# A change to a kernel

A Trainium2 kernel in raw Bass. Each change is traced through the code before it is run; then its result is given, and at the end why.

## The inputs

The reference program's inputs, by name, type and shape:

~~~text
x: float32 [8192, 128]
adj: float32 [8192, 8192]
L0_gnn_gcn_w: float32 [128, 128]
L0_gnn_gcn_b: float32 [128]
L0_gnn_ln_g: float32 [128]
L0_gnn_ln_b: float32 [128]
L0_gnn_w_in: float32 [128, 512]
L0_gnn_conv_w: float32 [256, 4]
L0_gnn_conv_b: float32 [256]
L0_gnn_w_xp: float32 [256, 40]
L0_gnn_w_dt: float32 [8, 256]
L0_gnn_b_dt: float32 [256]
L0_gnn_A_log: float32 [256, 16]
L0_gnn_D_skip: float32 [256]
L0_gnn_w_out: float32 [256, 128]
L0_ffn_W_ih: float32 [512, 128]
L0_ffn_W_hh: float32 [512, 128]
L0_ffn_b_ih: float32 [512]
L0_ffn_b_hh: float32 [512]
L0_ffn_W_lin: float32 [2, 128]
L0_ffn_b_lin: float32 [2]
L0_ffn_fw_att: float32 [1, 128]
L0_ffn_bw_att: float32 [1, 128]
~~~

## The kernel

This version passes the check below. Parts that the changes do not touch are left out, as marked.

~~~python
from contextlib import ExitStack
import numpy as np
import concourse.bass as bass
from concourse import mybir
N = 8192
D = 128
P = 128
CH = 512
NC = N // CH
BLK = N // P
PB = 4
PIECES = BLK // PB
# ... lines 13 to 15 left out
DIRECT = NC - 3
DI = 256
HV = DI // P
DS = 16
TAPS = 4
HALO = TAPS - 1
# ... lines 22 to 24 left out
SEG = 32
WARM = 32
NSEG = N // SEG
SPC = CH // SEG
HS = NSEG // 2
BG = 2
# ... lines 31 to 40 left out
VSIZE = dict(gcn_b=1, ln_g=1, ln_b=1, conv_b=HV, conv_w=HV * TAPS, b_dt=HV, d_skip=HV, fw=1, bw=1,
             a_log=HV * DS, w_lin=2, b_lin=2)
VOFF, _o = {}, 0
for _n, _s in VSIZE.items():
    VOFF[_n] = _o
    _o += _s
VTOT = _o
# ... lines 48 to 53 stand in the diff
POST_STEPS = sum(s[2] == "post" for s in SHARED)
def shared_index(step, k, pre, post):
    if isinstance(k, int):
        before = PRE_STEPS * (min(k, NC + 1) - 1) + POST_STEPS * max(0, k - 3)
    else:
        before = (PRE_STEPS + POST_STEPS) * k - (PRE_STEPS + 3 * POST_STEPS)
    names = [s[0] for s in SHARED if (pre and s[2] == "pre") or (post and s[2] == "post")]
    return before + names.index(step)
# ... lines 62 to 70 left out
def wait(eng, sem, value):
    if not (isinstance(value, int) and value <= 0):
        eng.wait_ge(sem, value)
# ... lines 74 to 83 left out
def build(nc, adj_t, x_rows, x_t, weights, vectors, lstm_bias, out_t):
# ... lines 85 to 88 left out
    xl_dram = nc.dram_tensor("xl_scratch", (NC, P, CH), F32, kind="Internal").ap()
    ctx = ExitStack()
    with ctx:
        def sb(name, shape, dt=F32):
            return ctx.enter_context(nc.sbuf_tensor(name, shape, dt))
        def sem(name):
            return ctx.enter_context(nc.semaphore(name))
        xh = sb("xh", [P, (SEG + 1) * NSEG])
        xn = xh[:, 0:N].rearrange("p (b d) -> p b d", d=D)
        hs = xh[:, :].rearrange("p (t s) -> p t s", s=NSEG)
        ring = sb("ring", [P, RING * PB * CH])
        xls = ring[:, :].rearrange("p (c t) -> p c t", c=NC)
# ... lines 101 to 105 left out
        ones_w = sb("ones_w", [P, P])
# ... lines 107 to 112 left out
        c_two = sb("c_two", [P, CH])
# ... lines 114 to 116 left out
        flag = sb("flag", [1, 1], I32)
        WORK = 29 * 1024 + 128
        work = sb("work", [P, WORK])
        at = [0]
        def carve(n):
            a = at[0]
            at[0] += n
            assert at[0] <= WORK, at[0]
            return work[:, a:a + n]
        def halves(ap):
            return ap.rearrange("p (h t) -> p h t", h=HV)
        W2 = HV * CH
# ... lines 129 to 151 stand in the diff
            return ap.rearrange("p h (t s) -> p h s t", s=SPC)
        sq_rows = work[:, 0:GB * D].rearrange("p (b d) -> p b d", d=D)
        stat = work[:, 4096:4096 + 4 * BLK].rearrange("p (k b) -> p k b", k=4)
# ... lines 155 to 162 stand in the diff
        c_st = tg_c[:, NSEG:2 * NSEG]
# ... lines 164 to 170 stand in the diff
        passes = carve(1)
        wlin = carve(P)
        tie = carve(1)
# ... lines 174 to 184 stand in the diff
            o = WOFF[name]
            return w_sb[:, o + lo:o + (WSIZE[name] if hi is None else hi)]
        def V(name, i=0):
            return v_sb[:, VOFF[name] + i:VOFF[name] + i + 1]
        bank = [ctx.enter_context(nc.psum_tensor(f"bank{i}", [P, CH], F32)) for i in range(8)]
        mixed, shared = bank[0], bank[2]
        da = [bank[1][:, :], bank[7][:, :]]
        y_bank = [bank[0], bank[6]]
        ident = xh[:, CH:CH + P]
        c_sb = [xh[:, (2 + i) * CH:(3 + i) * CH] for i in range(2)]
        b_bank = [bank[3], bank[4]]
# ... lines 196 to 208 stand in the diff
        c_row_in = [sem(f"c_row_in{i}") for i in range(2)]
        c_stored = sem("c_stored")
        row_sum, row_mean, row_centred, row_sq = sems("row_sum row_mean row_centred row_sq")
        row_var, row_ln, row_rstd, xn_ready = sems("row_var row_ln row_rstd xn_ready")
        adj_used, mixed_copied = sems("adj_used mixed_copied")
        shared_written, shared_read = sems("shared_written shared_read")
        squared, ln_ready, rstd_ready, h_ready = sems("squared ln_ready rstd_ready h_ready")
        cen_ready, pool_hc_done = sems("cen_ready pool_hc_done")
        halo_ready, tap_ready, tap_done, u_ready, sz_ready = sems("halo_ready tap_ready tap_done u_ready sz_ready")
        high_ready, r1_ready, mid_rounded, mid_ready, low_ready = sems("high_ready r1_ready mid_rounded mid_ready low_ready")
        pos_dt, exp_dt, one_dt, log_dt = sems("pos_dt exp_dt one_dt log_dt")
        less_dt = sem("less_dt")
        rem_dt, sum_dt, dt_ready, dtu_ready = sems("rem_dt sum_dt dt_ready dtu_ready")
        b_ready, c_ready, da_ready, dbu_done = sems("b_ready c_ready da_ready dbu_done")
        scan_done, state_saved, hc_done, y_added = sems("scan_done state_saved hc_done y_added")
        c_copied, y_summed, ident_ready = sems("c_copied y_summed ident_ready")
        skip_ready, y_skip, y_ready = sems("skip_ready y_skip y_ready")
        y_half_sum, y_half, last_hc = sems("y_half_sum y_half last_hc")
        x1_stored, psq_ready, prstd_ready = sems("x1_stored psq_ready prstd_ready")
        xl_ready, xl_stored, xls_in = sems("xl_ready xl_stored xls_in")
        lstm_init, guess_ready, gates_ready = sems("lstm_init guess_ready gates_ready")
        out_gate_ready, sg_ready, ig_fc_ready = sems("out_gate_ready sg_ready ig_fc_ready")
        cell_ready, tc_ready, hid_ready = sems("cell_ready tc_ready hid_ready")
        agree_ready, agree_sum, flag_ready = sems("agree_ready agree_sum flag_ready")
        flag_seen, check_step = sems("flag_seen check_step")
        logit_ready, wsel_ready, cum_ready, h2_ready = sems("logit_ready wsel_ready cum_ready h2_ready")
        a_ready, e_ready, fin_ready, inc_ready = sems("a_ready e_ready fin_ready inc_ready")
        total_ready, k_ready, x1_in, out_ready, out_done = sems("total_ready k_ready x1_in out_ready out_done")
# ... lines 237 to 251 left out
        def make_xl(eng, ops, k):
            eng.wait_ge(prstd_ready, k - 2)
            if isinstance(k, int) and k - 3 >= DIRECT:
                dest = xls[:, k - 3, :]
                eng.wait_ge(adj_used, PIECES * NC)
            else:
                dest = xlc
                wait(eng, xl_stored, 16 * (k - 3))
            ops.tensor_tensor(out=dest, in0=xd, in1=prs, op=ALU.mult).then_inc(xl_ready, 1)
            if isinstance(k, int) and k - 3 >= DIRECT:
                eng.wait_ge(xl_ready, k - 2)
                ops.memset(xls[0:1, k - 3, :], 1.0).then_inc(xl_one, 1)
        @block.sync
        def _(sp):
            def load_x(g):
                cols = slice(g * GB * D, (g + 1) * GB * D)
# ... lines 268 to 285 stand in the diff
                        if isinstance(k, int) and k == 0:
                            if j + 1 < XG:
                                load_x(j + 1)
                            if j == PIECES - 1:
# ... lines 290 to 295 stand in the diff
            sp.wait_ge(x1_stored, 16 * NC)
            sp.wait_ge(xl_ready, NC)
            sp.dma_start(x1_all, x1_dram.rearrange("c p t -> p c t")).then_inc(x1_in, 16)
            for i in range(NC):
                sp.wait_ge(out_ready, i + 1)
                sp.dma_start(out_t[i], final[:, i, :]).then_inc(out_done, 16)
            sp.wait_ge(out_done, 16 * NC)
        @block.tensor
        def _(pe):
            def fold_bias():
                pe.wait_ge(fold_ready, 6)
                pe.wait_ge(bias_loaded, 16)
                nc.tensor.matmul(shared[:, :], less_first[:, :], W("w_ih"), start=True, stop=False)
                nc.tensor.matmul(shared[:, :], first_row[:, :], bias_rows, start=False, stop=True).then_inc(folded, 1)
                pe.wait_ge(w_ih_ready, 1)
            def step(k, par, adj, pre, scan, post):
                if isinstance(k, int) and k == 1:
                    pe.wait_ge(consts_in, 32)
                    pe.wait_ge(consts_ready, 1)
# ... lines 315 to 317 left out
                def shared_step(name, k=k, pre=pre, post=post):
                    i = shared_index(name, k, pre, post)
                    wait(pe, shared_read, i)
# ... lines 321 to 329 left out
                    elif name in ("xc0", "xc1", "z0", "z1"):
                        b = ("xc0", "xc1", "z0", "z1").index(name)
                        pe.wait_ge(h_ready, k)
                        ins = [(W("w_in", b * P, (b + 1) * P), ht)]
                    elif name == "dbc":
                        pe.wait_ge(u_ready, k)
                        out = shared[0:XPW, :]
                        ins = [(W("w_xp", h * XPW, (h + 1) * XPW), u[1 - par][:, h, :]) for h in range(HV)]
                    elif name in ("dt0", "dt1"):
                        h = int(name[2])
# ... lines 340 to 345 stand in the diff
                    elif name == "pcen":
                        ins = [(cen_w[:, :], x1c)]
                    else:
                        pe.wait_ge(psq_ready, k - 2)
                        ins = [(mean_w[:, :], psq)]
                    for n, (a, b) in enumerate(ins):
                        if name == "out" and k == NC + 2:
                            pe.wait_ge(y_half, n + 1)
                        last = nc.tensor.matmul(out, a, b, start=(n == 0), stop=(n == len(ins) - 1))
                    last.then_inc(shared_written, 1)
# ... lines 356 to 358 left out
                def spread_c(n):
# ... lines 360 to 366 left out
                    elif n >= 2:
                        wait(pe, hc_done, hc_count(cs, n - 2, False))
# ... lines 369 to 371 left out
                def spread_b(s):
                    if s < DS - 2 and scan:
                        wait(pe, dbu_done, DS * cs + (s + 1))
                        spread(b_bank, b_ready, s + 2, s)
                    if s >= DS - 2 and pre:
# ... lines 377 to 382 left out
                        wait(pe, dbu_done, DS * (k - 1) + (n - 1))
# ... lines 384 to 388 left out
                def state_sum(n, c):
# ... lines 390 to 395 left out
                    else:
                        wait_hc(pe, c, n)
                    for h in range(HV):
# ... lines 399 to 404 stand in the diff
                        if now is not None and slot == now + part and (pre if stage == "pre" else post):
                            if name != "pvar" or not pvar_late(k):
                                shared_step(name)
                if pvar_late(k - 1):
                    shared_step("pvar", k - 1, True, True)
                for s in range(16):
                    if scan and not drains(k) and s >= 1:
                        spread_c(s - 1)
                    if drains(k):
# ... lines 414 to 419 stand in the diff
                            wait(pe, mixed_copied, k)
                        r = s % RING
                        if not scan:
                            if isinstance(k, int) and k == 0 and s * PB % GB == 0:
                                pe.wait_ge(xn_ready, s * PB // GB + 1)
                        pe.wait_ge(adj_in[r], 16 * (PIECES // RING) * k + 16 * (s // RING + 1))
                        for b in range(PB):
                            if b == PB // 2:
                                mid_slot(s)
                            j = s * PB + b
                            a = ring[:, (r * PB + b) * CH:(r * PB + b + 1) * CH]
                            last = nc.tensor.matmul(mixed[:, :], xn[:, j, :], a, start=(j == 0), stop=(j == BLK - 1))
# ... lines 432 to 437 stand in the diff
                            state_sum(s - 2, cs)
                if scan and not drains(k):
                    spread_c(DS - 1)
            iterations(step)
# ... lines 442 to 448 stand in the diff
            pe.reg_mov(go_on, 1)
            def inputs(t, b):
                return xls[:, b * (NC // 2):(b + 1) * (NC // 2), bass.ds(t * SPC, SPC)]
            def input_part(t, tau_par, b, alone=False):
                for q in range(3):
                    last = nc.tensor.matmul(cell_gates[b][tau_par][:, q * HS:(q + 1) * HS], W("w_ih", q * D, (q + 1) * D),
# ... lines 455 to 474 stand in the diff
            def two_steps(t, done, first, last_pair, from_zero=False, earlier=None):
# ... lines 476 to 482 stand in the diff
                            input_part(t + e + 1, 1 - e, b)
            def run_steps(begin, done, from_zero=False, earlier=None):
                two_steps(begin, done, True, False, from_zero, earlier)
# ... lines 486 to 496 stand in the diff
            pe.wait_ge(guess_ready, 1)
            with pe.While(lambda: pe.snap(go_on)):
                pn = pe.snap(pass_no)
                run_steps(0, 2 * SEG * pn + 2 * WARM, earlier=SEG * pn)
# ... lines 501 to 507 stand in the diff
                pe.sem_inc(flag_seen, 1)
                pe.reg_load(go_on, flag[0:1, 0:1])
                pe.reg_add(pass_no, pass_no, 1)
        @block.scalar
        def _(act):
            act.dma_start(bias_rows, lstm_bias).then_inc(bias_loaded, 16)
            act.preload_act_table_set(LN_EXP)
            act.wait_ge(consts_ready, 1)
            for g in range(XG):
# ... lines 517 to 522 left out
                nc.scalar.activation(stat[:, 2, blk], stat[:, 1, blk], ACT.Ln,
                                     bias=eps[:, :], scale=1.0 / D).then_inc(row_ln, 1)
# ... lines 525 to 529 left out
            nc.scalar.activation(a_neg[:, :], v_sb[:, o:o + HV * DS], ACT.Exp).then_inc(init_done, 1)
            def step(k, par, adj, pre, scan, post):
                cs, q = k - 2, 1 - par
                def written(name):
                    act.wait_ge(shared_written, shared_index(name, k, pre, post) + 1)
                def pre_part(s):
                    if s == 0:
                        written("gcn")
                        nc.scalar.activation(ht, shared[:, :], ACT.Relu, bias=V("gcn_b")).then_inc(shared_read, 1)
                    if s == 1:
                        written("cen")
                        nc.scalar.activation(sq, shared[:, :], ACT.Square).then_inc(squared, 1)
                        nc.scalar.activation(ht, shared[:, :], ACT.Copy).then_inc(shared_read, 1)
                    if s == 2:
                        written("var")
                        wait(act, xl_ready, k - 3)
                        nc.scalar.activation(rs, shared[:, :], ACT.Ln, bias=eps[:, :]).then_inc(ln_ready, 1)
                        act.wait_ge(ln_ready, k)
                        nc.scalar.activation(shared[:, :], rs, ACT.Exp, scale=-0.5).then_inc(rstd_ready, 1)
                    if s == 3:
                        act.wait_ge(shared_read, shared_index("var", k, pre, post) + 1)
                        nc.scalar.activation(ht, ht, ACT.Identity, bias=V("ln_b"), scale=V("ln_g")).then_inc(h_ready, 1)
                    def tap(i, dest):
                        for h in range(HV):
                            if i == 0:
                                last = nc.scalar.activation(dest[:, h, :], xc[q][:, h, i:i + CH], ACT.Identity,
                                                            bias=V("conv_b", h), scale=V("conv_w", h * TAPS + i))
                            else:
                                last = nc.scalar.activation(dest[:, h, :], xc[q][:, h, i:i + CH], ACT.Copy,
# ... lines 559 to 592 left out
                    if s == 10:
                        for h in range(HV):
                            written(f"dt{h}")
                            nc.scalar.activation(wa[:, h, :], shared[:, :], ACT.Relu, bias=V("b_dt", h)).then_inc(pos_dt, 1)
                            nc.scalar.activation(wb[:, h, :], shared[:, :], ACT.Abs, bias=V("b_dt", h)).then_inc(shared_read, 1)
                    if s == 11:
                        act.wait_ge(shared_read, shared_index("dt1", k, pre, post) + 1)
# ... lines 600 to 606 left out
                    if s == 12:
                        act.wait_ge(r1_ready, k)
                        nc.scalar.activation(bc_mid[:, :], r1[0:PARTS * BC, :], ACT.Copy).then_inc(mid_rounded, 1)
                        act.wait_ge(mid_rounded, k)
                        nc.scalar.activation(bc_parts[q][BC:2 * BC, :], bc_mid[BC:2 * BC, :], ACT.Copy).then_inc(mid_ready, 1)
                def post_part(s):
                    if s == 0:
                        for h in range(HV):
                            last = nc.scalar.activation(yv[:, h, :], u[q][:, h, :], ACT.Copy, scale=V("d_skip", h))
                        last.then_inc(skip_ready, 1)
                    if s == 13:
                        act.wait_ge(shared_read, shared_index("out", k, pre, post) + 1)
                        act.dma_start(x1_dram[k - 3], x1c).then_inc(x1_stored, 16)
                        wait(act, xl_ready, k - 3)
                        written("pcen")
                        nc.scalar.activation(psq, shared[:, :], ACT.Square).then_inc(psq_ready, 1)
                        nc.scalar.activation(xd, shared[:, :], ACT.Copy).then_inc(shared_read, 1)
                    if s == 14 and not pvar_late(k):
                        post_deviation(k, pre, post)
                def post_deviation(k, pre, post, parts=(0, 1)):
                    i = shared_index("pvar", k, pre, post)
                    if 0 in parts:
                        act.wait_ge(shared_written, i + 1)
                        nc.scalar.activation(prs, shared[:, :], ACT.Ln, bias=eps[:, :]).then_inc(shared_read, 1)
                    if 1 in parts:
                        act.wait_ge(shared_read, i + 1)
                        nc.scalar.activation(prs, prs, ACT.Exp, scale=-0.5).then_inc(prstd_ready, 1)
                def copy_c(n):
                    act.wait_ge(c_ready, c_spreads(cs, n))
# ... lines 636 to 641 stand in the diff
                    act.wait_ge(c_stored, 16 * (cs + 1))
                    wait(act, pool_hc_done, hc_count(cs, n, True) - 2)
                    act.dma_start(c_rows[b], c_dram[cs, n:n + 1, :].broadcast_to([P, CH])).then_inc(c_row_in[b], 16)
                def save_state(c, n):
                    act.wait_ge(scan_done, HV * DS * c + HV * (n + 1))
                    nc.scalar.activation(hstate[:, HV * n:HV * n + HV], hb[n % 2][:, :, CH - 1],
                                         ACT.Copy).then_inc(state_saved, 1)
                for s in range(16):
                    if scan and s >= 1 and drains(k):
                        copy_c(s - 1)
                    if pre and s == 0:
                        act.wait_ge(adj_used, PIECES * k)
                        nc.scalar.activation(m1, mixed[:, :], ACT.Copy).then_inc(mixed_copied, 1)
                    if k == 1 and s == 0:
                        act.wait_ge(folded, 1)
                        nc.scalar.activation(W("w_ih"), shared[:, :], ACT.Copy).then_inc(w_ih_ready, 1)
                    if s == 0 and pvar_late(k - 1):
                        post_deviation(k - 1, True, True, (0,))
                    if scan:
                        if s == 0:
                            act.wait_ge(dt_ready, cs + 1)
                        for h in range(HV):
                            wait(act, scan_done, HV * DS * cs + (HV * (s - 1) + h + 1))
                            nc.scalar.activation(da[h], dt[par][:, h, :], ACT.Exp,
                                                 scale=a_neg[:, h * DS + s:h * DS + s + 1]).then_inc(da_ready, 1)
                        if s > 0:
# ... lines 668 to 673 stand in the diff
                        load_c(C_LOAD[s])
                    if pre:
# ... lines 676 to 681 stand in the diff
            act.preload_act_table_set("sigmoid_and_others")
            act.wait_ge(lstm_init, 2)
            pass_no = act.alloc_register("act_pass")
# ... lines 685 to 691 stand in the diff
                    nc.scalar.activation(tg_c_half[:, b, 0, :], g[:, 2 * HS:3 * HS], ACT.Tanh)
# ... lines 693 to 716 stand in the diff
                act.sem_inc(flag_seen, 1)
                act.reg_load(go_on, flag[0:1, 0:1])
                act.reg_add(pass_no, pass_no, 1)
        @block.gpsimd
        def _(pool):
            nc.gpsimd.memset(cen_w[:, :], -1.0 / D).then_inc(cen_ready, 1)
            pool.wait_ge(cen_ready, 1)
            nc.gpsimd.affine_select(out=cen_w[:, :], in_=cen_w[:, :], compare_op=ALU.not_equal, fill=1.0 - 1.0 / D, base=0,
# ... lines 725 to 743 left out
            def step(k, par, adj, pre, scan, post):
                cs, q = k - 2, 1 - par
                def add_tap(s):
                    i = s - 4
                    pool.wait_ge(tap_ready, TAPS * (k - 1) + (i + 1))
                    if i > 1:
                        pool.wait_ge(tap_done, HALO * (k - 1) + (i - 1))
# ... lines 751 to 776 left out
                def make_dtu():
                    pool.wait_ge(dt_ready, k)
                    nc.gpsimd.tensor_tensor(out=dtu[q], in0=dt[q], in1=u[q], op=ALU.mult).then_inc(dtu_ready, 1)
                def post_part(s):
                    if s == 0 and not drains(k):
                        pool.wait_ge(y_added, (DS - 1) * (k - 2))
                        pool.wait_ge(skip_ready, k - 2)
                        nc.gpsimd.tensor_tensor(out=yv, in0=yv, in1=acc, op=ALU.add).then_inc(y_skip, 1)
# ... lines 785 to 787 left out
                def gate_y():
                    pool.wait_ge(y_skip, k - 2)
                    pool.wait_ge(sz_ready, k - 2)
                    nc.gpsimd.tensor_tensor(out=by_step(yp), in0=by_token(yv), in1=by_token(sz[q]), op=ALU.mult).then_inc(y_ready, 1)
# ... lines 792 to 799 left out
                def make_hc(n):
# ... lines 801 to 803 left out
                    else:
# ... lines 805 to 807 left out
                        c = c_rows[b]
                    pool.wait_ge(scan_done, HV * DS * cs + HV * (n + 1))
                    if drains(k):
                        if n < 2:
                            pool.wait_ge(y_added, (DS - 1) * (NC - 2))
                        wait(pool, y_summed, DS * (cs - (NC - 2)) + (n - 1))
                    elif n >= 2:
                        pool.wait_ge(y_added, (DS - 1) * cs + max(n - 2, 1))
                    else:
# ... lines 817 to 825 stand in the diff
                    pool.wait_ge(ident_ready, 1)
                    nc.gpsimd.affine_select(out=ident, in_=ident, compare_op=ALU.not_equal, fill=1.0, base=0,
                                            pattern=[[-1, P]], channel_multiplier=1).then_inc(ident_ready, 1)
                if drains(k) and pvar_late(k - 1):
                    make_xl(pool, nc.gpsimd, k - 1)
                for s in range(16):
                    if post and s == 0:
# ... lines 833 to 839 left out
                    if post and drains(k) and k < NC + 2 and s == (2 if k == NC else 3):
                        gate_y()
                    if pre and drains(k) and planned(k, s, "pre") == 13:
# ... lines 843 to 848 left out
                    if pre and not drains(k) and s == 13:
# ... lines 850 to 854 left out
                if post and drains(k) and k < NC + 2:
# ... lines 856 to 863 left out
            with pool.While(lambda: pool.snap(go_on)):
                pn = pool.snap(pass_no)
# ... lines 866 to 876 left out
        def _(dve):
# ... lines 878 to 913 left out
            def step(k, par, adj, pre, scan, post):
# ... lines 915 to 930 left out
                def finish_y():
# ... lines 932 to 935 left out
                    else:
                        dve.wait_ge(y_summed, DS * (k - NC))
                        for h in range(HV):
                            last = nc.vector.tensor_tensor(out=yv[:, h, :], in0=yv[:, h, :], in1=y_bank[h][:, :], op=ALU.add)
# ... lines 940 to 987 left out
                for s in range(16):
# ... lines 989 to 998 left out
                    for h in range(HV):
                        dve.wait_ge(da_ready, HV * DS * cs + (HV * s + h + 1))
                        if h == 0:
                            dve.wait_ge(dbu_done, DS * cs + s + 1)
                            wait(dve, state_saved, DS * cs + (s - 1))
                            wait_hc(dve, cs, s - 2)
                        nc.vector.tensor_tensor_scan(hb[s % 2][:, h, :], da[h], dbu[s % 2][:, h, :],
                                                     hstate[:, HV * s + h:HV * s + h + 1],
                                                     ALU.mult, ALU.add).then_inc(scan_done, 1)
# ... lines 1008 to 1019 left out
            def cell_step(t, done, between=None):
                for b in range(2):
                    seg = slice(b * HS, (b + 1) * HS)
                    dve.wait_ge(sg_ready, done + b + 1)
                    nc.vector.tensor_tensor(out=ig_fc[b].rearrange("p (k s) -> p k s", k=2),
                                            in0=sg[b][:, 0:2 * HS].rearrange("p (k s) -> p k s", k=2),
                                            in1=tg_c_half[:, b], op=ALU.mult).then_inc(ig_fc_ready, 1)
                    dve.wait_ge(ig_fc_ready, done + b + 1)
                    nc.vector.tensor_tensor(out=c_st[:, seg], in0=ig_fc[b][:, 0:HS], in1=ig_fc[b][:, HS:2 * HS],
                                            op=ALU.add).then_inc(cell_ready, 1)
                    if between is not None:
                        between[2 * b]()
                    dve.wait_ge(tc_ready, done + b + 1)
                    nc.vector.tensor_tensor(out=hs[:, t + 1, seg], in0=sg[b][:, 2 * HS:3 * HS], in1=tc[b],
                                            op=ALU.mult).then_inc(hid_ready, 1)
                    if between is not None:
                        between[2 * b + 1]()
            with dve.Fori(SEG - WARM, SEG) as t:
                cell_step(t, 2 * t - 2 * (SEG - WARM))
            dve.wait_ge(hid_ready, 2 * WARM)
            nc.vector.tensor_copy(hs[:, 0, 1:NSEG], hs[:, SEG, 0:NSEG - 1])
# ... lines 1041 to 1046 stand in the diff
                pn = dve.snap(pass_no)
                hid_base = 2 * SEG * pn + 2 * WARM
                done = SEG * pn
                def select(u, q):
                    dve.wait_ge(logit_ready, done + u + 1)
                    nc.vector.scalar_tensor_tensor(out=wsel[q], in0=l_bank[q][:, 0:NSEG], scalar=tie, in1=hs[:, u + 1, :],
                                                   op0=ALU.is_gt, op1=ALU.mult).then_inc(wsel_ready, 1)
                def accumulate(u, q):
                    dve.wait_ge(wsel_ready, done + u + 3)
                    nc.vector.tensor_tensor(out=cum[q], in0=cum[1 - q], in1=wsel[q], op=ALU.add).then_inc(cum_ready, 1)
                def own_term(u, q):
                    cols = bass.ds(u * SPC, SPC)
                    dve.wait_ge(a_ready, done + u + 3)
                    nc.vector.scalar_tensor_tensor(out=final[:, :, cols], in0=by_chunk_seg(wsel[q]), scalar=negfw,
                                                   in1=final[:, :, cols], op0=ALU.mult, op1=ALU.add).then_inc(e_ready, 1)
                def sum_term(u, q):
                    cols = bass.ds(u * SPC, SPC)
                    dve.wait_ge(e_ready, done + u + 1)
                    dve.wait_ge(cum_ready, SEG * pn + pn + u + 2)
# ... lines 1066 to 1069 left out
                base = checks * pn + links_before
                k = [0]
                def then(ins):
                    k[0] += 1
                    ins.then_inc(check_step, 1)
                    dve.wait_ge(check_step, base + k[0])
                nc.vector.memset(cum[1], 0.0).then_inc(cum_ready, 1)
# ... lines 1077 to 1083 left out
                dve.wait_ge(hid_ready, hid_base + 2 * SEG)
                E = NSEG - 1
                nc.vector.tensor_tensor(out=diff[:, E:2 * E], in0=c_st[:, 0:E], in1=c_in[:, 1:NSEG], op=ALU.subtract)
                then(nc.vector.tensor_tensor(out=diff[:, 0:E], in0=hs[:, SEG, 0:E], in1=hs[:, 0, 1:NSEG], op=ALU.subtract))
                then(nc.vector.tensor_tensor(out=diff, in0=diff, in1=diff, op=ALU.mult))
                nc.vector.tensor_tensor(out=diff[:, E:2 * E], in0=diff[:, E:2 * E], in1=c_tol, op=ALU.is_le)
                then(nc.vector.tensor_scalar(diff[:, 0:E], diff[:, 0:E], TOL * TOL, None, ALU.is_le))
                nc.vector.reduce_sum(agree, diff, axis=AX.X).then_inc(agree_ready, 1)
                nc.vector.tensor_copy(hs[:, 0, 1:NSEG], hs[:, SEG, 0:E])
                then(nc.vector.tensor_scalar(passes, passes, 1.0, None, ALU.add))
                nc.vector.tensor_scalar(alive, passes, float(NSEG), None, ALU.is_lt)
# ... lines 1095 to 1101 stand in the diff
                        part()
                nc.vector.tensor_tensor_scan(inc[:, 1:1 + NSEG], cum[1], cum[1], inc[:, 0:1], ALU.add,
                                             ALU.bypass).then_inc(inc_ready, 1)
                dve.wait_ge(inc_ready, pn + 1)
                nc.vector.tensor_tensor(out=bw_total, in0=inc[:, NSEG:1 + NSEG], in1=V("bw"), op=ALU.mult).then_inc(total_ready, 1)
                dve.wait_ge(total_ready, pn + 1)
                nc.vector.tensor_scalar(k_seg, inc[:, 0:NSEG], fwbw, bw_total, ALU.mult, ALU.add).then_inc(k_ready, 1)
                dve.wait_ge(k_ready, pn + 1)
                dve.wait_ge(fin_ready, SEG * pn + SEG)
                dve.wait_ge(flag_ready, pn + 1)
# ... lines 1112 to 1156 left out
~~~

## The check

Each version is built for the chip and then run in the instruction-level simulator with its race detector on. The run must end, and the outputs must be finite and agree with the reference within bounds. A version can fail by a data race, a semaphore race, a deadlock, NaN or inf, wrong values, a read of memory that it has not written, or a refusal by the build. The simulator fills memory that was never written with NaN and refuses most reads of bytes that still belong to an earlier tile.

## Change 1, to the kernel above

~~~diff
--- before.py
+++ after.py
@@ -48,6 +48,7 @@
 SHARED = [("gcn", 0.5, "pre"), ("cen", 1, "pre"), ("var", 2, "pre"), ("xc0", 4, "pre"), ("xc1", 4.5, "pre"),
           ("z0", 5.5, "pre"), ("z1", 6.5, "pre"), ("dbc", 9, "pre"), ("dt0", 10, "pre"), ("dt1", 10.5, "pre"),
           ("out", 11.5, "post"), ("pcen", 12.5, "post"), ("pvar", 13.5, "post")]
+O_SHARED = 9
 POOL_HC = (1, 3, 8, 10)
 C_LOAD = {0: 1, 2: 3, 6: 8, 8: 10}
 PRE_STEPS = sum(s[2] == "pre" for s in SHARED)
@@ -129,23 +130,26 @@
         dbu = [halves(carve(W2)) for _ in range(2)]
         hb = [halves(carve(W2)) for _ in range(2)]
         hc = [halves(carve(W2)) for _ in range(2)]
-        xc = [halves(carve(HV * (HALO + CH + 1))) for _ in range(2)]
         u = [halves(carve(W2)) for _ in range(2)]
         sz = [halves(carve(W2)) for _ in range(2)]
-        dt = [halves(carve(W2)) for _ in range(2)]
-        dtu = [halves(carve(W2)) for _ in range(2)]
+        dt, dtu = [None, halves(carve(W2))], [None, halves(carve(W2))]
+        yv = halves(carve(W2))
+        yp = halves(carve(W2))
+        sq, rs = carve(CH), carve(CH)
+        xt = [carve(CH) for _ in range(2)]
+        late_only = at[0]
+        x1c, xd = carve(CH), carve(CH)
+        xlc = carve(CH)
+        c_rows = [carve(CH), c_two[:, :]]
+        scanned = at[0]
+        dt[0], dtu[0] = halves(carve(W2)), halves(carve(W2))
         acc = halves(carve(W2))
-        yv = halves(carve(W2))
         pre_only = at[0]
         wa, wb, wc, wd = (halves(carve(W2)) for _ in range(4))
-        m1, ht, sq, rs = (carve(CH) for _ in range(4))
+        m1, ht = (carve(CH) for _ in range(2))
         dbc, r1 = carve(CH), carve(CH)
-        xt = [carve(CH) for _ in range(2)]
-        x1c, xd = carve(CH), carve(CH)
+        xc = [halves(carve(HV * (HALO + CH + 1))) for _ in range(2)]
         psq, prs = sq, rs
-        yp = halves(carve(W2))
-        xlc = carve(CH)
-        c_rows = [carve(CH), c_two[:, :]]
         def by_token(ap):
             return ap.rearrange("p h (s t) -> p h s t", s=SPC)
         def by_step(ap):
@@ -155,8 +159,13 @@
         at[0] = 0
         x1_all = carve(N).rearrange("p (c t) -> p c t", c=NC)
         final = carve(N).rearrange("p (c t) -> p c t", c=NC)
-        assert at[0] <= pre_only
-        at[0] = pre_only
+        assert at[0] <= late_only
+        at[0] = late_only
+        wsel = [carve(NSEG) for _ in range(2)]
+        cum = [carve(NSEG) for _ in range(2)]
+        diff = carve(2 * NSEG)[:, 0:2 * (NSEG - 1)]
+        h2 = [carve(NSEG) for _ in range(2)]
+        assert at[0] == scanned
         c_in = carve(NSEG)
         tg_c = carve(2 * NSEG)
         tg_c_half = tg_c.rearrange("p (k b s) -> p b k s", k=2, b=2)
@@ -164,7 +173,6 @@
         sg = [carve(3 * HS) for _ in range(2)]
         ig_fc = [carve(2 * HS) for _ in range(2)]
         tc = [carve(HS) for _ in range(2)]
-        diff = carve(2 * (NSEG - 1))
         c_tol = carve(NSEG - 1)
         agree = carve(1)
         alive = carve(1)
@@ -174,11 +182,11 @@
         bw_total = carve(1)
         negfw = carve(1)
         fwbw = carve(1)
-        wsel = [carve(NSEG) for _ in range(2)]
-        cum = [carve(NSEG) for _ in range(2)]
-        h2 = [carve(NSEG) for _ in range(2)]
         inc = carve(1 + NSEG)
-        k_seg = carve(NSEG)
+        assert at[0] <= pre_only
+        k_seg = c_two[:, 0:NSEG]
+        at[0] = pre_only
+        o_in = [carve(N // BG).rearrange("p (c t) -> p c t", c=NC // BG) for _ in range(BG)]
         def by_chunk_seg(ap):
             return ap.rearrange("p (c s) -> p c s", s=SPC)
         def W(name, lo=0, hi=None):
@@ -196,13 +204,15 @@
         c_bank = [bank[5], bank[6]]
         cell_gates = [[bank[0], bank[1]], [bank[2], bank[3]]]
         out_gate = [bank[4], bank[5]]
-        count_ps = bank[4]
         l_bank = [bank[6], bank[7]]
+        count_ps = bank[6][:, NSEG:NSEG + 1]
+        o_bank = [bank[2]] * O_SHARED + [bank[i] for i in (7, 1, 3, 7, 6, 7, 6)]
         def sems(names):
             return [sem(n) for n in names.split()]
         consts_in, bias_loaded = sems("consts_in bias_loaded")
         consts_ready, sel_ready, init_done, fold_ready = sems("consts_ready sel_ready init_done fold_ready")
-        folded, w_ih_ready, xl_one = sems("folded w_ih_ready xl_one")
+        folded, w_ih_ready, xl_one, ones_stored = sems("folded w_ih_ready xl_one ones_stored")
+        o_made, o_saved, o_placed = sems("o_made o_saved o_placed")
         x_in = [sem(f"x_in{i}") for i in range(XG)]
         adj_in = [sem(f"adj_in{i}") for i in range(RING)]
         xt_in = [sem(f"xt_in{i}") for i in range(2)]
@@ -268,18 +278,22 @@
                 sp.dma_start(xh[:, cols], x_rows[:, cols]).then_inc(x_in[g], 16)
             load_x(0)
             def step(k, par, adj, pre, scan, post):
+                if k == 2:
+                    sp.wait_ge(consts_ready, 1)
+                    sp.dma_start(xl_dram[0:DIRECT, 0, :].rearrange("c (r d) -> c r d", d=P),
+                                 ones_w[0:DIRECT, :].unsqueeze(1).broadcast_to([DIRECT, CH // P, P])).then_inc(ones_stored, 16)
                 if post:
                     wait(sp, x1_stored, 16 * (k - 4))
                     sp.dma_start(xt[1 - par], x_t[k - 3]).then_inc(xt_in[1 - par], 16)
                 if isinstance(k, int) and k == NC:
                     sp.wait_ge(xl_ready, k - 3)
-                    sp.dma_start(xl_dram[k - 4], xlc).then_inc(xl_stored, 16)
+                    sp.dma_start(xl_dram[k - 4, 1:P, :], xlc[1:P, :]).then_inc(xl_stored, 16)
                 if adj:
                     for j in range(PIECES):
                         r = j % RING
                         if j == 6 and not (isinstance(k, int) and k < 4):
                             sp.wait_ge(xl_ready, k - 3)
-                            sp.dma_start(xl_dram[k - 4], xlc).then_inc(xl_stored, 16)
+                            sp.dma_start(xl_dram[k - 4, 1:P, :], xlc[1:P, :]).then_inc(xl_stored, 16)
                         wait(sp, adj_used, PIECES * k + (j - RING + 1))
                         sp.dma_start(ring[:, r * PB * CH:(r + 1) * PB * CH],
                                      adj_t[k, :, j * PB * CH:(j + 1) * PB * CH]).then_inc(adj_in[r], 16)
@@ -290,6 +304,7 @@
                                 sp.dma_start(w_sb[:, :], weights).then_inc(consts_in, 16)
                                 sp.dma_start(v_sb[:, :], vectors).then_inc(consts_in, 16)
             iterations(step)
+            sp.wait_ge(ones_stored, 16)
             sp.wait_ge(adj_used, PIECES * NC)
             sp.wait_ge(xl_stored, 16 * DIRECT)
             sp.dma_start(xls[:, 0:DIRECT, :], xl_dram[0:DIRECT].rearrange("c p t -> p c t")).then_inc(xls_in, 16)
@@ -340,6 +355,8 @@
                         o = WOFF["w_dt"] + h * P
                         ins = [(w_sb[0:XPW, o:o + P], dbc[0:XPW, :])]
                     elif name == "out":
+                        if k == NC + 1:
+                            pe.wait_ge(o_saved, O_SHARED)
                         if k < NC + 2:
                             pe.wait_ge(y_ready, k - 2)
                         ins = [(W("w_out", h * D, (h + 1) * D), yp[:, h, :]) for h in range(HV)]
@@ -399,6 +416,19 @@
                         last = nc.tensor.matmul(y_bank[h][:, :], ident, hc[n % 2][:, h, :], start=(n == 0),
                                                 stop=(n == DS - 1))
                     last.then_inc(y_summed, 1)
+                def o_input(c):
+                    if c < O_SHARED:
+                        pe.wait_ge(xls_in, 16)
+                        pe.wait_ge(shared_read, shared_index("out", k, pre, post))
+                        wait(pe, o_saved, c)
+                    else:
+                        if c >= DIRECT:
+                            pe.wait_ge(xl_one, c - DIRECT + 1)
+                        if c < O_SHARED + 2:
+                            pe.wait_ge(scan_done, HV * DS * NC)
+                        if c >= O_SHARED + 3:
+                            pe.wait_ge(o_saved, c - 2)
+                    nc.tensor.matmul(o_bank[c][:, :], W("w_ih", 3 * D, 4 * D), xls[:, c, :], start=True, stop=True).then_inc(o_made, 1)
                 def shared_steps(s, part):
                     for name, slot, stage in SHARED:
                         now = planned(k, s, stage)
@@ -414,6 +444,15 @@
                         spread_b(s)
                         if scan:
                             spread_c(s)
+                    if k == NC + 2 and s == 0:
+                        o_input(O_SHARED)
+                    if k == NC + 2 and s == 2:
+                        o_input(O_SHARED + 1)
+                        o_input(O_SHARED + 2)
+                    if k == NC + 2 and s == 12:
+                        o_input(O_SHARED + 3)
+                    if k == NC + 2 and s == 14:
+                        o_input(O_SHARED + 4)
                     shared_steps(s, 0)
                     if adj:
                         if s == 0:
@@ -432,6 +471,8 @@
                         last.then_inc(adj_used, 1)
                     else:
                         mid_slot(s)
+                        if k == NC + 1 and 2 <= s < 2 + O_SHARED:
+                            o_input(s - 2)
                         if s < 2 and drains(k - 1):
                             state_sum(DS - 2 + s, cs - 1)
                         if scan and s >= 2:
@@ -442,7 +483,6 @@
             pe.wait_ge(lstm_init, 2)
             pe.wait_ge(w_ih_ready, 1)
             pe.wait_ge(xls_in, 16)
-            pe.wait_ge(xl_one, 1)
             pass_no = pe.alloc_register("pe_pass")
             go_on = pe.alloc_register("pe_go")
             pe.reg_mov(pass_no, 0)
@@ -455,20 +495,25 @@
                                             inputs(t, b), start=(q == 0), stop=alone and q == 2, skip_group_check=True)
                 if alone:
                     last.then_inc(gates_ready, 1)
-            def out_part(t, b, alone=False):
-                last = nc.tensor.matmul(out_gate[b][:, 0:HS], W("w_ih", 3 * D, 4 * D), inputs(t, b), start=True, stop=alone)
-                if not alone:
-                    last = nc.tensor.matmul(out_gate[b][:, 0:HS], W("w_hh", 3 * D, 4 * D), hs[:, t, b * HS:(b + 1) * HS],
-                                            start=False, stop=True)
-                last.then_inc(out_gate_ready, 1)
-            def hidden_part(t, tau_par, b, done):
-                wait(pe, hid_ready, done)
+            def o_alone(t, b):
+                nc.tensor.matmul(out_gate[b][:, 0:HS], W("w_ih", 3 * D, 4 * D), inputs(t, b), start=True,
+                                 stop=True).then_inc(out_gate_ready, 1)
+            def out_part(t, b, placed):
+                pe.wait_ge(o_placed, placed)
+                nc.tensor.matmul(out_gate[b][:, 0:HS], W("w_hh", 3 * D, 4 * D), hs[:, t, b * HS:(b + 1) * HS],
+                                 start=False, stop=True, skip_group_check=True).then_inc(out_gate_ready, 1)
+            def o_late(c):
+                pe.wait_ge(o_saved, c - 1)
+                nc.tensor.matmul(o_bank[c][:, :], W("w_ih", 3 * D, 4 * D), xls[:, c, :], start=True, stop=True).then_inc(o_made, 1)
+            def hidden_part(t, tau_par, b, done, first=False):
+                if not first:
+                    pe.wait_ge(hid_ready, done)
                 for q in range(3):
                     last = nc.tensor.matmul(cell_gates[b][tau_par][:, q * HS:(q + 1) * HS], W("w_hh", q * D, (q + 1) * D),
                                             hs[:, t, b * HS:(b + 1) * HS],
                                             start=False, stop=(q == 2), skip_group_check=True)
                 last.then_inc(gates_ready, 1)
-                out_part(t, b)
+                out_part(t, b, done)
             def logits(u, q, earlier):
                 pe.wait_ge(wsel_ready, earlier + u + 1)
                 nc.tensor.matmul(l_bank[q][:, 0:NSEG], wlin, hs[:, u + 1, :], start=True, stop=True).then_inc(logit_ready, 1)
@@ -476,7 +521,7 @@
                 for e in range(2):
                     for b in range(2):
                         if not (from_zero and e == 0):
-                            hidden_part(t + e, e, b, 0 if first and e == 0 else done + 2 * (t + e) + (b - 1))
+                            hidden_part(t + e, e, b, done + 2 * (t + e) + (b - 1), first and e == 0)
                         if earlier is not None and b == 1 and not (first and e == 0):
                             logits(t + (e - 1), 1 - e, earlier)
                         if not (last_pair and e == 1):
@@ -486,11 +531,17 @@
                 with pe.Fori(begin + 2, SEG - 3, 2) as t:
                     two_steps(t, done, False, False, False, earlier)
                 two_steps(SEG - 2, done, False, True, False, earlier)
+            pe.wait_ge(o_saved, O_SHARED + 3)
             for b in range(2):
-                if b == 1:
-                    pe.wait_ge(xl_one, 1 + NC - DIRECT)
-                input_part(SEG - WARM, 0, b, True)
-                out_part(SEG - WARM, b, True)
+                if b == 0:
+                    input_part(SEG - WARM, 0, b, True)
+                    o_alone(SEG - WARM, b)
+                    o_late(NC - 2)
+                else:
+                    pe.wait_ge(xl_one, NC - DIRECT)
+                    input_part(SEG - WARM, 0, b, True)
+                    o_alone(SEG - WARM, b)
+                    o_late(NC - 1)
             run_steps(SEG - WARM, -2 * (SEG - WARM), from_zero=True)
             for b in range(2):
                 input_part(0, 0, b)
@@ -501,7 +552,7 @@
                 pe.wait_ge(hid_ready, 2 * SEG * pn + 2 * (WARM + SEG))
                 logits(SEG - 1, 1, SEG * pn)
                 pe.wait_ge(agree_ready, pn + 1)
-                nc.tensor.matmul(count_ps[:, 0:1], ones_w[:, :], agree, start=True, stop=True).then_inc(agree_sum, 1)
+                nc.tensor.matmul(count_ps, ones_w[:, :], agree, start=True, stop=True).then_inc(agree_sum, 1)
                 for b in range(2):
                     input_part(0, 0, b)
                 pe.wait_ge(flag_ready, pn + 1)
@@ -636,6 +687,12 @@
                     act.wait_ge(adj_used, PIECES * NC)
                     wait_hc(act, cs, n - 2)
                     nc.scalar.activation(c_sb[n % 2], c_bank[0][:, :], ACT.Copy).then_inc(c_copied, 1)
+                def save_o(c):
+                    act.wait_ge(o_made, c + 1)
+                    if c == 0:
+                        act.wait_ge(dtu_ready, NC)
+                        act.wait_ge(c_stored, 16 * NC)
+                    nc.scalar.activation(o_in[c // (NC // BG)][:, c % (NC // BG), :], o_bank[c][:, :], ACT.Copy).then_inc(o_saved, 1)
                 def load_c(n):
                     i = POOL_HC.index(n)
                     b = (len(POOL_HC) * par + i) % 2
@@ -668,6 +725,8 @@
                             save_state(cs, s - 1)
                         elif not (isinstance(k, int) and k == 2):
                             save_state(cs - 1, DS - 1)
+                    if k == NC + 1 and 3 <= s < 3 + O_SHARED:
+                        save_o(s - 3)
                     if s == 0 and pvar_late(k - 1):
                         post_deviation(k - 1, True, True, (1,))
                     if scan and not drains(k) and s in C_LOAD:
@@ -676,6 +735,11 @@
                         pre_part(planned(k, s, "pre"))
                     if post:
                         post_part(planned(k, s, "post"))
+                    if k == NC + 2 and s == 1:
+                        for c in range(O_SHARED, O_SHARED + 3):
+                            save_o(c)
+                    if k == NC + 2 and s in (14, 15):
+                        save_o(O_SHARED + 3 + s - 14)
                 if scan and k == NC:
                     copy_c(DS - 1)
             iterations(step)
@@ -685,7 +749,12 @@
             go_on = act.alloc_register("act_go")
             act.reg_mov(pass_no, 0)
             act.reg_mov(go_on, 1)
-            def cell_step(t, e, done):
+            def save_o_late(c):
+                act.wait_ge(o_made, c + 1)
+                nc.scalar.activation(o_in[1][:, c - NC // BG, :], o_bank[c][:, :], ACT.Copy).then_inc(o_saved, 1)
+            def place_o(t, b):
+                nc.scalar.activation(out_gate[b][:, 0:HS], o_in[b][:, :, bass.ds(t * SPC, SPC)], ACT.Copy).then_inc(o_placed, 1)
+            def cell_step(t, e, done, following, opening=False):
                 for b in range(2):
                     act.wait_ge(gates_ready, done + b + 1)
                     g = cell_gates[b][e]
@@ -693,24 +762,39 @@
                     nc.scalar.activation(sg[b][:, 0:2 * HS], g[:, 0:2 * HS], ACT.Sigmoid).then_inc(sg_ready, 1)
                     act.wait_ge(out_gate_ready, done + b + 1)
                     nc.scalar.activation(sg[b][:, 2 * HS:3 * HS], out_gate[b][:, 0:HS], ACT.Sigmoid)
+                    if opening:
+                        if b == 1:
+                            save_o_late(NC - 2)
+                            save_o_late(NC - 1)
+                        act.wait_ge(o_saved, NC // BG if b == 0 else NC)
+                    place_o(following, b)
                     act.wait_ge(cell_ready, done + b + 1)
                     nc.scalar.activation(tc[b], c_st[:, b * HS:(b + 1) * HS], ACT.Tanh).then_inc(tc_ready, 1)
             def double(u, q, earlier):
                 act.wait_ge(a_ready, earlier + u + 1)
                 nc.scalar.activation(h2[q], hs[:, u + 1, :], ACT.Copy, scale=2.0).then_inc(h2_ready, 1)
-            with act.Fori(SEG - WARM, SEG - 1, 2) as t:
+            assert WARM == SEG
+            cell_step(0, 0, 0, 1, True)
+            cell_step(1, 1, 2, 2)
+            with act.Fori(2, SEG - 3, 2) as t:
                 for e in range(2):
-                    cell_step(t + e, e, 2 * (t + e) - 2 * (SEG - WARM))
+                    cell_step(t + e, e, 2 * (t + e), t + (e + 1))
+            cell_step(SEG - 2, 0, 2 * (SEG - 2), SEG - 1)
+            cell_step(SEG - 1, 1, 2 * (SEG - 1), 0)
             with act.While(lambda: act.snap(go_on)):
                 pn = act.snap(pass_no)
                 base = 2 * SEG * pn + 2 * WARM
-                cell_step(0, 0, base)
-                cell_step(1, 1, base + 2)
+                cell_step(0, 0, base, 1)
+                cell_step(1, 1, base + 2, 2)
                 double(0, 0, SEG * pn)
-                with act.Fori(2, SEG - 1, 2) as t:
+                with act.Fori(2, SEG - 3, 2) as t:
                     for e in range(2):
-                        cell_step(t + e, e, base + 2 * (t + e))
+                        cell_step(t + e, e, base + 2 * (t + e), t + (e + 1))
                         double(t + (e - 1), 1 - e, SEG * pn)
+                for e in range(2):
+                    t = SEG - 2 + e
+                    cell_step(t, e, base + 2 * t, (t + 1) % SEG)
+                    double(t - 1, 1 - e, SEG * pn)
                 act.wait_ge(hid_ready, base + 2 * SEG)
                 double(SEG - 1, 1, SEG * pn)
                 act.wait_ge(flag_ready, pn + 1)
@@ -817,9 +901,6 @@
                         wait(pool, y_added, (DS - 1) * cs + (n - 1))
                     nc.gpsimd.tensor_tensor(out=hc[n % 2], in0=hb[n % 2], in1=c.unsqueeze(1).broadcast_to([P, HV, CH]),
                                             op=ALU.mult).then_inc(pool_hc_done, 1)
-                if isinstance(k, int) and k == NC + 1:
-                    pool.wait_ge(xls_in, 16)
-                    nc.gpsimd.memset(xls[0:1, 0:DIRECT, :], 1.0).then_inc(xl_one, 1)
                 if drains(k) and k == NC:
                     pool.wait_ge(adj_used, PIECES * NC)
                     nc.gpsimd.memset(ident, 0.0).then_inc(ident_ready, 1)
@@ -1041,6 +1122,7 @@
             link(nc.vector.tensor_copy(c_in[:, 1:NSEG], c_st[:, 0:NSEG - 1]))
             nc.vector.tensor_copy(c_st, c_in).then_inc(guess_ready, 1)
             dve.sem_inc(wsel_ready, 2)
+            dve.wait_ge(x1_stored, 16 * NC)
             dve.wait_ge(guess_ready, 1)
             links_before = n[0]
             with dve.While(lambda: dve.snap(go_on)):
@@ -1095,7 +1177,7 @@
                 then(nc.vector.tensor_copy(c_in[:, 1:NSEG], c_st[:, 0:E]))
                 nc.vector.tensor_copy(c_st, c_in)
                 dve.wait_ge(agree_sum, pn + 1)
-                nc.vector.scalar_tensor_tensor(out=flag[:, :], in0=count_ps[0:1, 0:1], scalar=float(2 * E * P),
+                nc.vector.scalar_tensor_tensor(out=flag[:, :], in0=count_ps[0:1, :], scalar=float(2 * E * P),
                                                in1=alive[0:1, :], op0=ALU.is_lt, op1=ALU.mult).then_inc(flag_ready, 1)
                 for last in (SEG - 2, SEG - 1):
                     for part in side(last, last % 2):
~~~

### Trace

1. Hunks in order.
- O_SHARED = 9.
- `work` re-carved: `dt[1]`, `dtu[1]`, `yv`, `yp`, `sq`, `rs`, `xt` low, then `x1c`, `xd`, `xlc`, `c_rows[0]`, then `dt[0]`, `dtu[0]`, `acc`, then pre-stage buffers with `xc`.
- `wsel`, `cum`, `diff`, `h2` move to `late_only`; the other late buffers start at `scanned`; `k_seg` goes into `c_two`; `o_in` goes over the pre-stage buffers.
- `count_ps` becomes bank 6, column 256; `o_bank` and new semaphores appear.
- SP writes ones to row 0 of `xl_dram`, and `xlc` stores rows 1 to 127.
- PE computes the output gate's input part per chunk (`o_input`, `o_late`); `out_part` accumulates on data that ACT places.
- ACT gains `save_o`, `save_o_late`, `place_o`, and peeled loops.
- Pool loses its row-0 memset and `xl_one` increment. DVE waits on `x1_stored` and reads the new `count_ps`.

2. Space, in fp32 words per partition. dbu, hb, hc, u, sz: 10240. dt[1], dtu[1]: 12288. yv, yp: 14336. sq, rs: 15360. xt: 16384 = `late_only`. x1c, xd, xlc, c_rows[0]: 18432 = `scanned`. dt[0], dtu[0], acc: 21504 = `pre_only`. Four W2: 25600; m1, ht, dbc, r1: 27648; xc 2×1032: 29712, within 29824. `x1_all` and `final` end at 16384, and 2048 more words reach 18432, so the equality assert holds. The late part is 256+512+768+512+256+255+2+130+3+257 = 2951, ending at 21383. `o_in` ends at 29696. All asserts hold.

3. Is a buffer reused while live? Taking par as the parity of k, chunk 15's scan at k=17 reads dt[1], below `scanned`; dt[0] dies at k=16. `wsel` lies on x1c, whose last DMA is covered by `dve.wait_ge(x1_stored, 16 * NC)`. `cum` lies on xd, whose last reader precedes `xl_one` 3, hence PE's gates and DVE's `hid_ready`. `diff` lies on xlc, whose stores precede `xls_in`. `o_in` lies on wa to xc; `save_o(0)` waits `dtu_ready` 16 and `c_stored` 256, and ACT has by then passed scan and C-spread waits of k=17. No conflict shows, although parts of the pre stage are left out.

4. Row of ones. The SP DMA writes `xl_dram[0:13, 0, :]` as 13×4×128 from ones_w, shapes equal, after `consts_ready`. The `xlc` stores write rows 1 to 127, disjoint. The load waits `ones_stored` 16 and `xl_stored` 208. The memset of ones_w is left out, so its tie to `consts_ready` is not shown.

5. Does k=17 deadlock? PE at s=2..10 issues c=0..8 into bank 2, with `shared_read` ≥ 160+42 = 202 and `o_saved` ≥ c. ACT at s saves c=s-3, made by PE at s-1; PE at s needs ACT's save at s. No cycle. `xls_in` depends on SP reaching past k=18, whose wait is `x1_stored` 16*14, chunks 0 to 13, stored by k=16. The "out" step waits `o_saved` 9, which needs "out" planned after s=10; `planned` is left out.

6. k=18: c=9, 10, 11 go to banks 7, 1, 3 after `scan_done` 512; ACT at s=1 needs `o_made` 12 from PE at s=2. PE at s=12 reuses bank 7 with `o_saved` 10 (c=9 saved). c=13 in bank 6 waits `o_saved` 11 and `xl_one` 1; the `y_half` waits cover y_bank[1] if "out" runs before s=14. o_late(14), bank 7, needs `o_saved` 13; o_late(15), bank 6, needs 14. Bank reuse is ordered.

7. Accumulating on ACT's writes. The Trainium skill's PSUM page says ScalarE writes do not change has_written, and a matmul without first_mm adds where the bit is set. `o_alone` with start=True sets the bits of banks 4 and 5, columns 0 to 127; the count matmul, which would clear bank 4, has moved away. So every later add finds set bits.

8. Counts. `place_o` in the opening step gives `o_placed` 1 and 2; out_part(1,0) asks 0+2+(-1) = 1, out_part(1,1) asks 2. After the warm pass the total is 64; the first pass asks 63 and 64. Middle trip t=10, b=0: 19, which is the placement by step 9, b=0. Fori(2, 29, 2) ends at 28, and 30, 31 are peeled. `(t + 1) % SEG` gives 0 at the end. Agreement throughout.

9. `count_ps` in bank 6: does DVE read logits there at that moment? PE waits `agree_ready`; DVE then only does SBUF work until `agree_sum`, and the shown `side(30, 0)` follows the flag. Cleared bits do not erase the logits' data. No overlap.

10. `place_o`: in is [128, 8, 16], out [128, 128], both 128 elements per partition. The Trainium skill does not say whether a builder demands equal ranks; this stays a small risk.

11. Direct chunks: who orders PE's reads of `xls[:, 13..15, :]`? make_xl writes the chunk with `xl_ready`, then `ops.memset(xls[0:1, k - 3, :], 1.0).then_inc(xl_one, 1)`. Only these three now increment: chunk 13 gives 1, 14 gives 2, 15 gives 3. `o_input(13)` waits 1. In the b == 0 branch PE runs input_part (chunks 0 to 7), o_alone (0 to 7), then `o_late(NC - 2)`, reading all of chunk 14. Its only wait is `pe.wait_ge(o_saved, c - 1)`, 13. `pe.wait_ge(xl_one, NC - DIRECT)` stands in the else branch, after it.

12. Can another wait carry chunk 14's row 0? PE's pvar at k=18 waits `psq_ready` 16, and ACT squared after `wait(act, xl_ready, k - 3)`, 15. That covers the multiply of chunk 14, but `xl_ready` precedes the memset, which is counted by `xl_one` alone. `o_saved` 13 concerns chunk 12. `y_half` is on the y path. `lstm_init` 2 has its increments left out; nothing printed ties it to that memset. PE needs `xl_one` ≥ 2 and has waited only 1. The engines run independently, so the write of partition 0 of chunk 14 and the matmul's read are unordered.

13. Weighing: the layout, the counts, bank reuse and the accumulation hold on the printed lines. The one open access is `o_late(NC - 2)` against the row-0 memset, which the race detector would report even if timing favoured the right value. Rank mismatch in `place_o` and an unseen ordering through `lstm_init` are the remaining doubts. The forecast is a data race on `xls[0:1, 14, :]`.

Verdict before the run: it fails with a data race (chance of passing: 27 in 100).

### Result

The version failed with a data race.

~~~text
RaceCondition: Single-core race (core 0)
READ(ring) without proper synchronization with prior op WRITE(ring) which is Pool instruction #505, but this READ is only synchronized with Pool instructions through #504.
Prior Instruction I-9209 :  PL Memset wait:S[xl_ready]>=15 out=[dt.float32@ring_set+7168:[[8192, 1], [1, 512]]] mode=Const constant=1065353216  update:S[xl_one]++1
Current Instruction I-3690 :  PE Matmult wait:S[o_saved]>=13 out=[dt.float32@bank7_set:[[512, 128], [1, 512]]] in=[dt.float32@ring_set+7168:[[8192, 128], [1, 512]], dt.float32@w_sb_set+1744:[[2384, 128], [1, 128]]] start_tensor_calc=True stop_tensor_calc=True tile_size=(128, 128) tile_position=(0, 0)  update:S[o_made]++1
~~~

## Trying a fix

Steps 11 and 12 found this fault: `o_late(NC - 2)` waits only for `o_saved` 13, then reads all of chunk 14 at ring+7168, while Pool's row-0 memset #505 announces itself through `xl_one` alone. A repair must supply that count. Waiting for all three increments leaves none uncounted.

~~~diff
--- before.py
+++ after.py
@@ -537,7 +537,7 @@
                     input_part(SEG - WARM, 0, b, True)
                     o_alone(SEG - WARM, b)
+                    pe.wait_ge(xl_one, NC - DIRECT)
                     o_late(NC - 2)
                 else:
-                    pe.wait_ge(xl_one, NC - DIRECT)
                     input_part(SEG - WARM, 0, b, True)
                     o_alone(SEG - WARM, b)
~~~

`xl_one` reaches 3 only after the memsets of chunks 13, 14 and 15, so both `o_late` reads and the b == 1 `input_part` are covered. A wait for 2 might count chunk 15's increment early if another engine makes it. No deadlock is expected, since the same wait already stood two matmul groups later. The remaining risk is a hidden fault in later placements, in buffer overlaps, or in the wait for 1 in `o_input`. Chance of passing: 84 in 100.

The patched version failed with a data race.

~~~text
RaceCondition: Single-core race (core 0)
WRITE(bank4) without proper synchronization with prior op READ(bank4) which is Activation instruction #1594, but this WRITE is only synchronized with Activation instructions through #1589.
Prior Instruction I-7297 : ACT Activation wait:S[out_gate_ready]>=1 out=[dt.float32@work_set+19456:[[29824, 128], [1, 128]]] in=[dt.float32@bank4_set:[[512, 128], [1, 128]], 0, 1, 0] func=ActivationFunctionType.Sigmoid 
Current Instruction I-7299 : ACT Activation wait:S[o_saved]>=8 out=[dt.float32@bank4_set:[[512, 128], [1, 128]]] in=[dt.float32@work_set+21520:[[29824, 128], [512, 8], [1, 16]], 0, 1, 0] func=ActivationFunctionType.Copy  update:S[o_placed]++1
~~~

### A second try, on top of the first

The first fault is gone: the run now stops at another one that it hid. In `cell_step`, the Sigmoid I-7297 (#1594) reads `out_gate[0]`, bank 4, and carries no increment. `place_o`, I-7299, then overwrites the same 128 columns, while ACT's waits reach only #1589. The wait for `o_saved` 8 counts saves made before that Sigmoid, and program order on one engine does not make a read followed by a write safe here. The added `place_o(following, b)` line set it off, at every step and for both banks. A repair needs a completion count on the Sigmoid and a wait before `place_o`. There are two Sigmoids of this kind per step, so the count due is `done + b + 1`, as for `out_gate_ready`.

~~~diff
--- before.py
+++ after.py
@@ -213,5 +213,5 @@
         consts_ready, sel_ready, init_done, fold_ready = sems("consts_ready sel_ready init_done fold_ready")
         folded, w_ih_ready, xl_one, ones_stored = sems("folded w_ih_ready xl_one ones_stored")
-        o_made, o_saved, o_placed = sems("o_made o_saved o_placed")
+        o_made, o_saved, o_placed, o_taken = sems("o_made o_saved o_placed o_taken")
         x_in = [sem(f"x_in{i}") for i in range(XG)]
         adj_in = [sem(f"adj_in{i}") for i in range(RING)]
@@ -762,5 +762,5 @@
                     nc.scalar.activation(sg[b][:, 0:2 * HS], g[:, 0:2 * HS], ACT.Sigmoid).then_inc(sg_ready, 1)
                     act.wait_ge(out_gate_ready, done + b + 1)
-                    nc.scalar.activation(sg[b][:, 2 * HS:3 * HS], out_gate[b][:, 0:HS], ACT.Sigmoid)
+                    nc.scalar.activation(sg[b][:, 2 * HS:3 * HS], out_gate[b][:, 0:HS], ACT.Sigmoid).then_inc(o_taken, 1)
                     if opening:
                         if b == 1:
@@ -768,4 +768,5 @@
                             save_o_late(NC - 1)
                         act.wait_ge(o_saved, NC // BG if b == 0 else NC)
+                    act.wait_ge(o_taken, done + b + 1)
                     place_o(following, b)
                     act.wait_ge(cell_ready, done + b + 1)
~~~

Each `place_o` now follows the completed Sigmoid on its bank. The warm steps give 64 increments, and a pass starts from `2 * WARM` plus `2 * SEG` per earlier pass, so the counts match. ACT waits only on work it has already issued, so no deadlock is added. The risks are one more semaphore, the registers that hold loop counts, and a later fault in the passes, such as bank 6 shared by `count_ps` and the logits. Chance of passing: 80 in 100.

The patched version passed the check.

The pass confirms that both reported races are closed; the patched version was not run on a chip. The first patch also makes `o_late(NC - 2)` wait for chunk 15's memset, giving up that overlap. That wait stood directly after the `o_late(NC - 2)` matmul, not "two matmul groups later". "At every step and for both banks" goes too far: in the opening step, b = 1 waits for `o_saved` 16, counted by a save issued after the Sigmoid.

## Why change 1 failed

The rule for the first fault: the Trainium skill's overview page says that the engines run in parallel and only semaphores order them. A wait on the multiply's count therefore says nothing of the memset behind it. Before the change, chunk 14 was read only by the b = 1 inputs, behind `pe.wait_ge(xl_one, 1 + NC - DIRECT)`, that is 4. A chip could read the product instead of 1.0 in row 0; how often was not run.

The rule for the second: the check wants a compute instruction's read complete before another instruction overwrites its bytes, through a wait for the read's own increment or one ordered after it, or through an explicit drain, also when one engine does both. Whether a chip would overwrite bytes that this Sigmoid still needs was not run. Before the change only PE wrote the output-gate banks. From step to step its `hidden_part` waited for `hid_ready`, which DVE counts after `tc_ready`, and ACT issues the Tanh behind `tc_ready` after the Sigmoid. `place_o` put a writer on ACT itself, ahead of that chain.

The trace in hindsight. Steps 11 and 12 decided the first fault, and the message bore them out.

The second fault lay outside the trace. Step 8 counted the placements and found the sums in agreement, but no step asked whether the Sigmoid's read of the bank was complete before ACT wrote it. Step 13's "one open access" was therefore one too few, and its finding that bank reuse holds was false for banks 4 and 5.

These hold when recounted: 29712 of 29824 words, 18432, 21383 and 29696, `shared_read` 202, `scan_done` 512, and placements 1, 2, 19, 63 and 64.

Step 11's "15 gives 3" assumed the order of increments; the engine for chunk 15 is not printed. Waiting for all three makes that order irrelevant. Steps 3, 4, 5 and 12 leaned on left-out lines (pre stage, ones memset, `planned`, `lstm_init`). The first result settles `lstm_init`: it did not order this memset. The patched version passed with the `place_o` shapes, so the rank doubt of step 10 is closed.

To carry over. When a change moves a read ahead of an existing wait, check that the new place still waits for the last writer of every row, here the row-0 memset as well as the multiply. Check too that the awaited count can only be reached with that writer's increment. When a change adds a writer to a buffer that a compute instruction reads, check that the last such read is complete before the write, through a wait for that read's increment or one ordered after it, or through an explicit drain, even on the same engine.
